# A change to a kernel

A Trainium2 kernel in raw Bass. Each change is traced through the code before it is run; then its result is given, and at the end why.

## The inputs

From the reference program:

~~~python
kernel_name = 'mk_rec_standalone_d1_rec_r8_fbc810'
_drawn_inputs = setup_inputs
def setup_inputs(seed: int=0):
    np.random.seed(seed)
    _w = jnp.asarray
    def _rec_inputs():
        import jax
        import jax.numpy as jnp
        _rk = jax.random.key(seed)
        r_target_key = -0.00154741 + 1.00114 * jax.random.normal(jax.random.fold_in(_rk, 1), (512, 64), jnp.float32)
        r_item_keys = -0.00010897 + 0.999902 * jax.random.normal(jax.random.fold_in(_rk, 2), (512, 200, 64), jnp.float32)
        r_item_values = 0.000157846 + 1.00013 * jax.random.normal(jax.random.fold_in(_rk, 3), (512, 200, 64), jnp.float32)
        r_mask = jax.random.randint(jax.random.fold_in(_rk, 4), (512, 200), 0, 2, jnp.int32)
        return (r_target_key, r_item_keys, r_item_values, r_mask)
    r_target_key, r_item_keys, r_item_values, r_mask = _rec_inputs()
    def _L0_rec_setup():
        import jax, jax.numpy as jnp
        import numpy as np
        B, L, D = (512, 200, 64)
        key = jax.random.key(seed)
        ks = jax.random.split(key, 7)
        target_key = jax.random.normal(ks[0], (B, D), dtype=jnp.float32)
        item_keys = jax.random.normal(ks[1], (B, L, D), dtype=jnp.float32)
        item_values = jax.random.normal(ks[2], (B, L, D), dtype=jnp.float32)
        mask = jax.random.randint(ks[3], (B, L), 0, 2, dtype=jnp.int32)
        scale = 1.0 / np.sqrt(D)
        W_target = jax.random.uniform(ks[4], (D, D), jnp.float32, -scale, scale)
        W_item = jax.random.uniform(ks[5], (D, D), jnp.float32, -scale, scale)
        W_value = jax.random.uniform(ks[6], (D, D), jnp.float32, -scale, scale)
        return {'target_key': target_key, 'item_keys': item_keys, 'item_values': item_values, 'mask': mask, 'W_target': W_target, 'W_item': W_item, 'W_value': W_value}
    _L0_rec_all = _L0_rec_setup()
    _L0_rec_in = {k: v for k, v in _L0_rec_all.items() if k in ('W_target', 'W_item', 'W_value')}
    del _L0_rec_all
    return {'r_target_key': r_target_key, 'r_item_keys': r_item_keys, 'r_item_values': r_item_values, 'r_mask': r_mask, 'L0_rec_W_target': _L0_rec_in['W_target'], 'L0_rec_W_item': _L0_rec_in['W_item'], 'L0_rec_W_value': _L0_rec_in['W_value']}
def setup_inputs(seed=0):
    import zlib
    import numpy as np
    out = dict(_drawn_inputs(seed))
    spreads = {}
    factors = {}
    for name, (base, spread) in spreads.items():
        noise = np.random.default_rng([zlib.crc32(name.encode()), seed]).standard_normal(out[name].shape)
        drawn = base * np.exp(spread * noise) if base else spread * noise
        out[name] = jnp.asarray(drawn.astype(out[name].dtype))
    for name, factor in factors.items():
        out[name] = (out[name] * factor).astype(out[name].dtype)
    return out
~~~

## The kernel

This version passes the check below.

~~~python
from contextlib import ExitStack
import concourse.bass as bass
from concourse import mybir
ALU = mybir.AluOpType
ACT = mybir.ActivationFunctionType
F32 = mybir.dt.float32
AX_X = mybir.AxisListType.X
P = 128
GRP = 4
GU = P // GRP
PAIRS = GU // 2
NT = 4
PAIRS_T = PAIRS // NT
FULL = 128
HALF = 64
EIGHTH = 8
HALVES = PAIRS // 2
HALVES_T = HALVES // NT
PITCH = GU + 2
PITCH_H = GU + 4
MASKED = 1.0e8
def masked_attention_kernel(nc, w_query, targets, w_value_cols, mask_rows, keys, values, out):
    B, D = out.shape
    L = mask_rows.shape[2]
    NBLK = B // P
    KB = L
    VB = 2 * D
    N_FULL = PAIRS_T * GRP
    N_HALF = HALVES_T * GRP
    KCOLS = N_FULL * KB
    VCOLS = (N_FULL + N_HALF + 1) * VB
    assert FULL + HALF + EIGHTH == L and 2 * D == P and B % P == 0
    CUT = N_FULL * VB
    out_blocks = out.rearrange("(n u) d -> n u d", u=P)
    with ExitStack() as ctx:
        def sb(name, shape, dt=F32):
            return ctx.enter_context(nc.sbuf_tensor(name, shape, dt))
        def psum(name, shape):
            return ctx.enter_context(nc.psum_tensor(name, shape, F32))
        def sem(name):
            return ctx.enter_context(nc.semaphore(name))
        key_ring = sb("key_ring", [P, NT, KCOLS])
        value_ring = sb("value_ring", [P, NT, VCOLS])
        w_query_sb = sb("w_query_sb", [D, 2, D])
        targets_sb = sb("targets_sb", [D, B])
        w_value_t = sb("w_value_t", [D, D])
        w_both = sb("w_both", [D, 2 * D])
        mask_sb = sb("mask_sb", [P, NBLK, L], mask_rows.dtype)
        mask_bias = sb("mask_bias", [P, NBLK, L])
        ident = sb("ident", [P, P])
        own_pair = sb("own_pair", [P, PAIRS, 2])
        pick = sb("pick", [P, 2, P])
        sta_query = sb("sta_query", [P, GRP, PAIRS, PITCH])
        sta_full = sb("sta_full", [P, GRP, PAIRS, PITCH])
        sta_half = sb("sta_half", [P, GRP, HALVES, PITCH_H])
        sta_eighth = sb("sta_eighth", [P, GRP, PAIRS, 2])
        biased = sb("biased", [P, L])
        neg_max = sb("neg_max", [P, 1])
        expd = sb("expd", [P, L])
        half_twice = sb("half_twice", [P, 2, HALF])
        eighth_again = sb("eighth_again", [P, PAIRS, EIGHTH])
        exp_sum = sb("exp_sum", [P, NBLK])
        inv_sum = sb("inv_sum", [P, NBLK])
        context = sb("context", [P, 2, D])
        context_t = sb("context_t", [D, P])
        result = sb("result", [P, NBLK, D])
        ps_query = psum("ps_query", [P, B])
        ps_scores = psum("ps_scores", [P, 512])
        ps_turn_full = psum("ps_turn_full", [P, 512])
        ps_turn_rest = psum("ps_turn_rest", [P, 512])
        ps_context = psum("ps_context", [P, 512])
        ps_small = psum("ps_small", [P, 512])
        ps_full_t = ps_turn_full[:, 0:P]
        ps_half_t = ps_turn_rest[:, 0:P]
        ps_eighth_t = ps_turn_rest[:, P:2 * P]
        ps_w_both = ps_small[0:D, 256:256 + 2 * D]
        ps_context_t = ps_small[0:D, 0:P]
        ps_project = ps_small[:, P:P + D]
        s_w_query = sem("s_w_query")
        s_targets = sem("s_targets")
        s_w_value = sem("s_w_value")
        s_mask = sem("s_mask")
        s_key = [sem(f"s_key{s}") for s in range(NT)]
        s_value = [sem(f"s_value{s}") for s in range(NT)]
        s_value_rest = sem("s_value_rest")
        s_key_used = sem("s_key_used")
        s_value_used = sem("s_value_used")
        s_fill = sem("s_fill")
        s_ident = sem("s_ident")
        s_pick = sem("s_pick")
        s_own = sem("s_own")
        s_query_zero = sem("s_query_zero")
        s_full_zero = sem("s_full_zero")
        s_half_zero = sem("s_half_zero")
        s_both = sem("s_both")
        s_both_copied = sem("s_both_copied")
        s_query = sem("s_query")
        s_sta_even = sem("s_sta_even")
        s_sta_odd = sem("s_sta_odd")
        s_mask_bias = sem("s_mask_bias")
        s_biased = sem("s_biased")
        s_neg_max = sem("s_neg_max")
        s_exp = sem("s_exp")
        s_half_twice = sem("s_half_twice")
        s_eighth_again = sem("s_eighth_again")
        s_inv_sum = sem("s_inv_sum")
        s_turn_full = sem("s_turn_full")
        s_turn_rest = sem("s_turn_rest")
        s_sta_full = sem("s_sta_full")
        s_sta_rest = sem("s_sta_rest")
        s_context = sem("s_context")
        s_context_t = sem("s_context_t")
        s_context_t_copied = sem("s_context_t_copied")
        s_project = sem("s_project")
        s_result = sem("s_result")
        s_stored = sem("s_stored")
        block = ctx.enter_context(nc.Block())
        @block.sync
        def _(sp):
            for n in range(NBLK):
                for s in range(NT):
                    if n > 0:
                        sp.wait_ge(s_key_used, NT * (n - 1) + s + 1)
                    sp.dma_start(key_ring[:, s, :], keys[n * NT + s]).then_inc(s_key[s], 16)
                for s in range(NT):
                    if n > 0:
                        sp.wait_ge(s_value_used, NT * (n - 1) + s + 1)
                    tile = values[n * NT + s]
                    if n == NBLK - 1 and s == NT - 1:
                        sp.dma_start(value_ring[:, s, 0:CUT], tile[:, 0:CUT]).then_inc(s_value[s], 16)
                        sp.dma_start(value_ring[:, s, CUT:], tile[:, CUT:]).then_inc(s_value_rest, 16)
                    else:
                        sp.dma_start(value_ring[:, s, :], tile).then_inc(s_value[s], 16)
        @block.gpsimd
        def _(pool):
            nc.gpsimd.memset(ident[:], 0.0).then_inc(s_fill, 1)
            pool.wait_ge(s_fill, 1)
            nc.gpsimd.affine_select(out=ident[:], in_=ident[:], compare_op=ALU.not_equal, fill=1.0, base=0,
                                    pattern=[[-1, P]], channel_multiplier=1).then_inc(s_ident, 1)
            nc.gpsimd.memset(own_pair[:], 1.0).then_inc(s_fill, 1)
            pool.wait_ge(s_fill, 2)
            nc.gpsimd.affine_select(out=own_pair[:], in_=own_pair[:], compare_op=ALU.is_ge, fill=0.0, base=0,
                                    pattern=[[-EIGHTH, PAIRS], [0, 2]], channel_multiplier=1).then_inc(s_fill, 1)
            pool.wait_ge(s_fill, 3)
            nc.gpsimd.affine_select(out=own_pair[:], in_=own_pair[:], compare_op=ALU.is_ge, fill=0.0,
                                    base=EIGHTH - 1, pattern=[[EIGHTH, PAIRS], [0, 2]],
                                    channel_multiplier=-1).then_inc(s_own, 1)
            nc.gpsimd.memset(sta_full[:], 0.0).then_inc(s_full_zero, 1)
            nc.gpsimd.memset(sta_half[:], 0.0).then_inc(s_half_zero, 1)
            nc.gpsimd.memset(pick[:], 0.0).then_inc(s_fill, 1)
            pool.wait_ge(s_fill, 4)
            for e in range(2):
                nc.gpsimd.affine_select(out=pick[:, e, e::2], in_=pick[:, e, e::2], compare_op=ALU.not_equal,
                                        fill=1.0, base=-e, pattern=[[-2, P // 2]],
                                        channel_multiplier=1).then_inc(s_pick, 1)
            for n in range(NBLK):
                pool.wait_ge(s_exp, n + 1)
                if n > 0:
                    pool.wait_ge(s_turn_rest, n)
                nc.gpsimd.tensor_copy(half_twice[:], expd[:, FULL:FULL + HALF].unsqueeze(1).to_broadcast([P, 2, HALF])) \
                    .then_inc(s_half_twice, 1)
        @block.scalar
        def _(act):
            act.dma_start(w_query_sb[:], w_query).then_inc(s_w_query, 16)
            act.dma_start(targets_sb[:], targets).then_inc(s_targets, 16)
            act.dma_start(mask_sb[:], mask_rows).then_inc(s_mask, 16)
            act.dma_start(w_value_t[:], w_value_cols).then_inc(s_w_value, 16)
            act.wait_ge(s_both, 1)
            nc.scalar.mul(w_both[:], ps_w_both, float(D) ** -0.5).then_inc(s_both_copied, 1)
            def place_odd_queries(n):
                if n == 0:
                    act.wait_ge(s_query_zero, 1)
                    act.wait_ge(s_query, 1)
                else:
                    act.wait_ge(s_query, 2)
                    act.wait_ge(s_key_used, NT * n)
                users = ps_query[D:P, n * P:(n + 1) * P].rearrange("p (g i e) -> p g i e", g=GRP, e=2)
                nc.scalar.copy(sta_query[D:P, :, :, 1], users[:, :, :, 1]).then_inc(s_sta_odd, 1)
            def exponentials(n):
                act.wait_ge(s_neg_max, n + 1)
                if n > 0:
                    act.wait_ge(s_turn_full, n)
                    act.wait_ge(s_half_twice, n)
                    act.wait_ge(s_eighth_again, n)
                nc.scalar.activation(expd[:], biased[:], ACT.Exp, bias=neg_max[:, 0:1], scale=1.0,
                                     accum_out=exp_sum[:, n:n + 1]).then_inc(s_exp, 1)
            def place_full(n):
                if n == 0:
                    act.wait_ge(s_full_zero, 1)
                act.wait_ge(s_turn_full, n + 1)
                nc.scalar.copy(sta_full[:, :, :, 0:2], ps_full_t.rearrange("p (g i e) -> p g i e", g=GRP, e=2)) \
                    .then_inc(s_sta_full, 1)
            def turn_context(n):
                act.wait_ge(s_context_t, n + 1)
                nc.scalar.copy(context_t[:], ps_context_t).then_inc(s_context_t_copied, 1)
            def finish(n):
                act.wait_ge(s_project, n + 1)
                act.wait_ge(s_inv_sum, n + 1)
                nc.scalar.activation(result[:, n, :], ps_project, ACT.Copy, scale=inv_sum[:, n:n + 1]) \
                    .then_inc(s_result, 1)
                act.wait_ge(s_result, n + 1)
                act.dma_start(out_blocks[n], result[:, n, :]).then_inc(s_stored, 16)
            place_odd_queries(0)
            for n in range(NBLK):
                if n > 0:
                    turn_context(n - 1)
                    finish(n - 1)
                exponentials(n)
                place_full(n)
                if n < NBLK - 1:
                    place_odd_queries(n + 1)
            turn_context(NBLK - 1)
            finish(NBLK - 1)
            act.wait_ge(s_stored, 16 * NBLK)
        @block.vector
        def _(dve):
            nc.vector.memset(sta_query[:], 0.0).then_inc(s_query_zero, 1)
            def place_even_queries(n):
                if n == 0:
                    dve.wait_ge(s_query_zero, 1)
                    dve.wait_ge(s_query, 1)
                else:
                    dve.wait_ge(s_query, 2)
                    dve.wait_ge(s_key_used, NT * n)
                users = ps_query[0:D, n * P:(n + 1) * P].rearrange("p (g i e) -> p g i e", g=GRP, e=2)
                nc.vector.tensor_copy(sta_query[0:D, :, :, 0], users[:, :, :, 0]).then_inc(s_sta_even, 1)
            def shift(n):
                dve.wait_ge(s_key_used, NT * (n + 1))
                if n == 0:
                    dve.wait_ge(s_mask_bias, 1)
                else:
                    dve.wait_ge(s_exp, n)
                nc.vector.tensor_tensor(biased[:], ps_scores[:, 0:L], mask_bias[:, n, :], ALU.add) \
                    .then_inc(s_biased, 1)
                dve.wait_ge(s_biased, n + 1)
                nc.vector.tensor_reduce(neg_max[:], biased[:], AX_X, ALU.max, negate=True).then_inc(s_neg_max, 1)
            def repeat_eighth(n):
                dve.wait_ge(s_exp, n + 1)
                if n > 0:
                    dve.wait_ge(s_turn_rest, n)
                nc.vector.tensor_copy(eighth_again[:],
                                      expd[:, FULL + HALF:L].unsqueeze(1).to_broadcast([P, PAIRS, EIGHTH])) \
                    .then_inc(s_eighth_again, 1)
            def place_rest(n):
                if n == 0:
                    dve.wait_ge(s_half_zero, 1)
                    dve.wait_ge(s_own, 1)
                dve.wait_ge(s_turn_rest, n + 1)
                halves = ps_half_t.rearrange("p (g h e) -> p g h e", g=GRP, e=4)
                nc.vector.tensor_copy(sta_half[0:HALF, :, :, 0:2], halves[0:HALF, :, :, 0:2]).then_inc(s_sta_rest, 1)
                nc.vector.tensor_copy(sta_half[HALF:P, :, :, 2:4], halves[HALF:P, :, :, 2:4]).then_inc(s_sta_rest, 1)
                nc.vector.tensor_tensor(
                    sta_eighth[:].rearrange("p g i e -> p g (i e)"), ps_eighth_t.rearrange("p (g m) -> p g m", g=GRP),
                    own_pair[:].rearrange("p i e -> p (i e)").unsqueeze(1).to_broadcast([P, GRP, GU]),
                    ALU.mult).then_inc(s_sta_rest, 1)
            def invert_sum(n):
                dve.wait_ge(s_exp, n + 1)
                nc.vector.reciprocal(inv_sum[:, n:n + 1], exp_sum[:, n:n + 1]).then_inc(s_inv_sum, 1)
            def take_context(n):
                dve.wait_ge(s_value_used, NT * (n + 1))
                if n > 0:
                    dve.wait_ge(s_context_t, n)
                nc.vector.tensor_copy(context[:], ps_context[:, 0:VB].rearrange("p (e d) -> p e d", e=2)) \
                    .then_inc(s_context, 1)
            place_even_queries(0)
            dve.wait_ge(s_mask, 16)
            nc.vector.tensor_scalar(mask_bias[:], mask_sb[:], -1.0, MASKED, ALU.add, ALU.mult).then_inc(s_mask_bias, 1)
            for n in range(NBLK):
                shift(n)
                repeat_eighth(n)
                place_rest(n)
                invert_sum(n)
                if n < NBLK - 1:
                    place_even_queries(n + 1)
                take_context(n)
        @block.tensor
        def _(pe):
            pe.wait_ge(s_w_query, 16)
            nc.tensor.matmul(ps_w_both, w_query_sb[:, 0, :],
                             w_query_sb[:, 1, :].unsqueeze(1).to_broadcast([D, 2, D]),
                             start=True, stop=True).then_inc(s_both, 1)
            pe.wait_ge(s_both_copied, 1)
            pe.wait_ge(s_targets, 16)
            nc.tensor.matmul(ps_query[:, 0:P], w_both[:], targets_sb[:, 0:P], start=True, stop=True) \
                .then_inc(s_query, 1)
            def window(sta, pitch, g, i):
                return sta[:, g].rearrange("p i c -> p (i c)")[:, i * GU:(i + 1) * GU]
            def score(n, s):
                pe.wait_ge(s_key[s], 16 * (n + 1))
                if s == 0:
                    pe.wait_ge(s_sta_even, n + 1)
                    pe.wait_ge(s_sta_odd, n + 1)
                    if n > 0:
                        pe.wait_ge(s_biased, n)
                for k in range(PAIRS_T):
                    for g in range(GRP):
                        c = (k * GRP + g) * KB
                        last = nc.tensor.matmul(
                            ps_scores[g * GU:(g + 1) * GU, 0:L], window(sta_query, PITCH, g, s * PAIRS_T + k),
                            key_ring[:, s, c:c + KB], start=s == 0 and k == 0,
                            stop=s == NT - 1 and k == PAIRS_T - 1)
                last.then_inc(s_key_used, 1)
            def turn_weights(n):
                if n == 0:
                    pe.wait_ge(s_ident, 1)
                pe.wait_ge(s_exp, n + 1)
                nc.tensor.transpose(ps_full_t, expd[:, 0:FULL], ident[:]).then_inc(s_turn_full, 1)
                if n > 0:
                    pe.wait_ge(s_sta_rest, 3 * n)
                pe.wait_ge(s_half_twice, n + 1)
                nc.tensor.transpose(ps_half_t, half_twice[:].rearrange("p r l -> p (r l)"), ident[:])
                pe.wait_ge(s_eighth_again, n + 1)
                nc.tensor.transpose(ps_eighth_t, eighth_again[:].rearrange("p r l -> p (r l)"), ident[:]) \
                    .then_inc(s_turn_rest, 1)
            def weigh(n, s):
                pe.wait_ge(s_value[s], 16 * (n + 1))
                if s == 0:
                    pe.wait_ge(s_sta_full, n + 1)
                    if n > 0:
                        pe.wait_ge(s_context, n)
                for k in range(PAIRS_T):
                    for g in range(GRP):
                        c = (k * GRP + g) * VB
                        nc.tensor.matmul(ps_context[g * GU:(g + 1) * GU, 0:VB],
                                         window(sta_full, PITCH, g, s * PAIRS_T + k), value_ring[:, s, c:c + VB],
                                         start=s == 0 and k == 0, stop=False)
                if s == 0:
                    pe.wait_ge(s_sta_rest, 3 * (n + 1))
                if n == NBLK - 1 and s == NT - 1:
                    pe.wait_ge(s_value_rest, 16)
                c = (N_FULL + N_HALF) * VB
                nc.tensor.matmul(ps_context[s * GU:(s + 1) * GU, 0:VB],
                                 sta_eighth[:, s].rearrange("p i e -> p (i e)"), value_ring[:, s, c:c + VB],
                                 start=False, stop=False)
                for k in range(HALVES_T):
                    for g in range(GRP):
                        c = (N_FULL + k * GRP + g) * VB
                        last = nc.tensor.matmul(
                            ps_context[g * GU:(g + 1) * GU, 0:VB], window(sta_half, PITCH_H, g, s * HALVES_T + k),
                            value_ring[:, s, c:c + VB], start=False, stop=s == NT - 1 and k == HALVES_T - 1)
                last.then_inc(s_value_used, 1)
            def pick_context(n):
                if n == 0:
                    pe.wait_ge(s_pick, 2)
                pe.wait_ge(s_context, n + 1)
                nc.tensor.matmul(ps_context_t, context[:, 0, :], pick[:, 0, :], start=True, stop=False)
                nc.tensor.matmul(ps_context_t, context[:, 1, :], pick[:, 1, :], start=False, stop=True) \
                    .then_inc(s_context_t, 1)
            def project(n):
                if n == 0:
                    pe.wait_ge(s_w_value, 16)
                else:
                    pe.wait_ge(s_result, n)
                pe.wait_ge(s_context_t_copied, n + 1)
                nc.tensor.matmul(ps_project, context_t[:], w_value_t[:], start=True, stop=True).then_inc(s_project, 1)
            for n in range(NBLK):
                for s in range(NT):
                    score(n, s)
                    if n == 0 and s == 0:
                        nc.tensor.matmul(ps_query[:, P:B], w_both[:], targets_sb[:, P:B], start=True, stop=True) \
                            .then_inc(s_query, 1)
                    if n > 0 and s == 0:
                        pick_context(n - 1)
                    if n > 0 and s == 1:
                        project(n - 1)
                turn_weights(n)
                for s in range(NT):
                    weigh(n, s)
            pick_context(NBLK - 1)
            project(NBLK - 1)
def kernel(**inputs):
    import numpy as np
    import concourse.bacc as bacc
    from concourse.bass_utils import run_bass_kernel_spmd
    target, mask = np.asarray(inputs["r_target_key"]), np.asarray(inputs["r_mask"])
    B, L = mask.shape
    D = target.shape[1]
    NBLK = B // P
    tiles = NBLK * NT
    k = np.asarray(inputs["r_item_keys"]).reshape(NBLK, GRP, NT, PAIRS_T, 2, L, D)
    k = k.transpose(0, 2, 4, 6, 3, 1, 5).reshape(tiles, P, PAIRS_T * GRP * L)
    v = np.asarray(inputs["r_item_values"]).reshape(NBLK, GRP, PAIRS, 2, L, D)
    full = v[..., 0:FULL, :].reshape(NBLK, GRP, NT, PAIRS_T, 2, FULL, D)
    full = full.transpose(0, 2, 5, 3, 1, 4, 6).reshape(tiles, P, PAIRS_T * GRP * 2 * D)
    half = v[..., FULL:FULL + HALF, :].reshape(NBLK, GRP, NT, HALVES_T, 2, 2, HALF, D)
    half = half.transpose(0, 2, 4, 6, 3, 1, 5, 7).reshape(tiles, P, HALVES_T * GRP * 2 * D)
    eighth = v[..., FULL + HALF:L, :].transpose(0, 1, 2, 4, 3, 5).reshape(tiles, P, 2 * D)
    arrays = {
        "w_query": np.stack([inputs["L0_rec_W_target"], inputs["L0_rec_W_item"]], axis=1),
        "targets": target.T,
        "w_value_cols": np.asarray(inputs["L0_rec_W_value"]).T,
        "mask_rows": mask.reshape(NBLK, P, L).transpose(1, 0, 2),
        "keys": k,
        "values": np.concatenate([full, half, eighth], axis=2),
    }
    arrays = {name: np.ascontiguousarray(a) for name, a in arrays.items()}
    nc = bacc.Bacc("TRN2", target_bir_lowering=False, num_devices=1)
    args = [nc.dram_tensor(name, a.shape, mybir.dt.from_np(a.dtype), kind="ExternalInput").ap()
            for name, a in arrays.items()]
    out = nc.dram_tensor("out", target.shape, F32, kind="ExternalOutput").ap()
    masked_attention_kernel(nc, *args, out)
    r = run_bass_kernel_spmd(nc, [arrays], core_ids=[0])
    return r.results[0]["out"]
~~~

## The check

Each version is built for the chip and then run in the instruction-level simulator with its race detector on. The run must end, and the outputs must be finite and agree with the reference within bounds. A version can fail by a data race, a semaphore race, a deadlock, NaN or inf, wrong values, a read of memory that it has not written, or a refusal by the build. The simulator fills memory that was never written with NaN and refuses most reads of bytes that still belong to an earlier tile.

## Change 1, to the kernel above

~~~diff
--- before.py
+++ after.py
@@ -19,6 +19,7 @@
 PITCH = GU + 2
 PITCH_H = GU + 4
 MASKED = 1.0e8
+CHAINS = 2
 def masked_attention_kernel(nc, w_query, targets, w_value_cols, mask_rows, keys, values, out):
     B, D = out.shape
     L = mask_rows.shape[2]
@@ -27,7 +28,8 @@
     VB = 2 * D
     N_FULL = PAIRS_T * GRP
     N_HALF = HALVES_T * GRP
-    KCOLS = N_FULL * KB
+    DT = D // NT
+    KCOLS = DT * KB
     VCOLS = (N_FULL + N_HALF + 1) * VB
     assert FULL + HALF + EIGHTH == L and 2 * D == P and B % P == 0
     CUT = N_FULL * VB
@@ -44,16 +46,17 @@
         w_query_sb = sb("w_query_sb", [D, 2, D])
         targets_sb = sb("targets_sb", [D, B])
         w_value_t = sb("w_value_t", [D, D])
-        w_both = sb("w_both", [D, 2 * D])
+        w_both = sb("w_both", [D, D])
         mask_sb = sb("mask_sb", [P, NBLK, L], mask_rows.dtype)
         mask_bias = sb("mask_bias", [P, NBLK, L])
         ident = sb("ident", [P, P])
         own_pair = sb("own_pair", [P, PAIRS, 2])
         pick = sb("pick", [P, 2, P])
-        sta_query = sb("sta_query", [P, GRP, PAIRS, PITCH])
+        query = sb("query", [P, NBLK, D])
         sta_full = sb("sta_full", [P, GRP, PAIRS, PITCH])
         sta_half = sb("sta_half", [P, GRP, HALVES, PITCH_H])
         sta_eighth = sb("sta_eighth", [P, GRP, PAIRS, 2])
+        half_biased = sb("half_biased", [P, L])
         biased = sb("biased", [P, L])
         neg_max = sb("neg_max", [P, 1])
         expd = sb("expd", [P, L])
@@ -64,8 +67,8 @@
         context = sb("context", [P, 2, D])
         context_t = sb("context_t", [D, P])
         result = sb("result", [P, NBLK, D])
-        ps_query = psum("ps_query", [P, B])
-        ps_scores = psum("ps_scores", [P, 512])
+        ps_query = psum("ps_query", [P, NBLK, D])
+        ps_chain = [psum(f"ps_chain{c}", [P, 512]) for c in range(CHAINS)]
         ps_turn_full = psum("ps_turn_full", [P, 512])
         ps_turn_rest = psum("ps_turn_rest", [P, 512])
         ps_context = psum("ps_context", [P, 512])
@@ -73,7 +76,7 @@
         ps_full_t = ps_turn_full[:, 0:P]
         ps_half_t = ps_turn_rest[:, 0:P]
         ps_eighth_t = ps_turn_rest[:, P:2 * P]
-        ps_w_both = ps_small[0:D, 256:256 + 2 * D]
+        ps_w_both = ps_small[0:D, 256:256 + D]
         ps_context_t = ps_small[0:D, 0:P]
         ps_project = ps_small[:, P:P + D]
         s_w_query = sem("s_w_query")
@@ -83,20 +86,19 @@
         s_key = [sem(f"s_key{s}") for s in range(NT)]
         s_value = [sem(f"s_value{s}") for s in range(NT)]
         s_value_rest = sem("s_value_rest")
-        s_key_used = sem("s_key_used")
         s_value_used = sem("s_value_used")
         s_fill = sem("s_fill")
         s_ident = sem("s_ident")
         s_pick = sem("s_pick")
         s_own = sem("s_own")
-        s_query_zero = sem("s_query_zero")
         s_full_zero = sem("s_full_zero")
         s_half_zero = sem("s_half_zero")
         s_both = sem("s_both")
         s_both_copied = sem("s_both_copied")
         s_query = sem("s_query")
-        s_sta_even = sem("s_sta_even")
-        s_sta_odd = sem("s_sta_odd")
+        s_query_copied = sem("s_query_copied")
+        s_term = sem("s_term")
+        s_half_biased = sem("s_half_biased")
         s_mask_bias = sem("s_mask_bias")
         s_biased = sem("s_biased")
         s_neg_max = sem("s_neg_max")
@@ -120,7 +122,7 @@
             for n in range(NBLK):
                 for s in range(NT):
                     if n > 0:
-                        sp.wait_ge(s_key_used, NT * (n - 1) + s + 1)
+                        sp.wait_ge(s_term, D * (n - 1) + (s + 1) * DT)
                     sp.dma_start(key_ring[:, s, :], keys[n * NT + s]).then_inc(s_key[s], 16)
                 for s in range(NT):
                     if n > 0:
@@ -167,15 +169,10 @@
             act.dma_start(w_value_t[:], w_value_cols).then_inc(s_w_value, 16)
             act.wait_ge(s_both, 1)
             nc.scalar.mul(w_both[:], ps_w_both, float(D) ** -0.5).then_inc(s_both_copied, 1)
-            def place_odd_queries(n):
-                if n == 0:
-                    act.wait_ge(s_query_zero, 1)
-                    act.wait_ge(s_query, 1)
-                else:
-                    act.wait_ge(s_query, 2)
-                    act.wait_ge(s_key_used, NT * n)
-                users = ps_query[D:P, n * P:(n + 1) * P].rearrange("p (g i e) -> p g i e", g=GRP, e=2)
-                nc.scalar.copy(sta_query[D:P, :, :, 1], users[:, :, :, 1]).then_inc(s_sta_odd, 1)
+            for n in range(2):
+                act.wait_ge(s_query, n + 1)
+                blocks = slice(n, n + 1 if n == 0 else NBLK)
+                nc.scalar.copy(query[:, blocks, :], ps_query[:, blocks, :]).then_inc(s_query_copied, 1)
             def exponentials(n):
                 act.wait_ge(s_neg_max, n + 1)
                 if n > 0:
@@ -200,38 +197,43 @@
                     .then_inc(s_result, 1)
                 act.wait_ge(s_result, n + 1)
                 act.dma_start(out_blocks[n], result[:, n, :]).then_inc(s_stored, 16)
-            place_odd_queries(0)
             for n in range(NBLK):
                 if n > 0:
                     turn_context(n - 1)
                     finish(n - 1)
                 exponentials(n)
                 place_full(n)
-                if n < NBLK - 1:
-                    place_odd_queries(n + 1)
             turn_context(NBLK - 1)
             finish(NBLK - 1)
             act.wait_ge(s_stored, 16 * NBLK)
         @block.vector
         def _(dve):
-            nc.vector.memset(sta_query[:], 0.0).then_inc(s_query_zero, 1)
-            def place_even_queries(n):
-                if n == 0:
-                    dve.wait_ge(s_query_zero, 1)
-                    dve.wait_ge(s_query, 1)
-                else:
-                    dve.wait_ge(s_query, 2)
-                    dve.wait_ge(s_key_used, NT * n)
-                users = ps_query[0:D, n * P:(n + 1) * P].rearrange("p (g i e) -> p g i e", g=GRP, e=2)
-                nc.vector.tensor_copy(sta_query[0:D, :, :, 0], users[:, :, :, 0]).then_inc(s_sta_even, 1)
+            def add_terms(n, s):
+                dve.wait_ge(s_key[s], 16 * (n + 1))
+                if s == 0:
+                    dve.wait_ge(s_query_copied, 1 if n == 0 else 2)
+                for j in range(DT):
+                    d = s * DT + j
+                    chain = ps_chain[d % CHAINS][:, 0:L]
+                    items, scale = key_ring[:, s, j * L:(j + 1) * L], query[:, n, d:d + 1]
+                    if d < CHAINS:
+                        if n > 0:
+                            dve.wait_ge(s_half_biased if d == 0 else s_biased, n)
+                        last = nc.vector.tensor_scalar(chain, items, scale, None, ALU.mult)
+                    else:
+                        dve.wait_ge(s_term, n * D + d - CHAINS + 1)
+                        last = nc.vector.scalar_tensor_tensor(chain, items, scale, chain, ALU.mult, ALU.add)
+                    last.then_inc(s_term, 1)
             def shift(n):
-                dve.wait_ge(s_key_used, NT * (n + 1))
+                dve.wait_ge(s_term, D * (n + 1))
                 if n == 0:
                     dve.wait_ge(s_mask_bias, 1)
                 else:
                     dve.wait_ge(s_exp, n)
-                nc.vector.tensor_tensor(biased[:], ps_scores[:, 0:L], mask_bias[:, n, :], ALU.add) \
-                    .then_inc(s_biased, 1)
+                nc.vector.tensor_tensor(half_biased[:], ps_chain[0][:, 0:L], mask_bias[:, n, :], ALU.add) \
+                    .then_inc(s_half_biased, 1)
+                dve.wait_ge(s_half_biased, n + 1)
+                nc.vector.tensor_tensor(biased[:], ps_chain[1][:, 0:L], half_biased[:], ALU.add).then_inc(s_biased, 1)
                 dve.wait_ge(s_biased, n + 1)
                 nc.vector.tensor_reduce(neg_max[:], biased[:], AX_X, ALU.max, negate=True).then_inc(s_neg_max, 1)
             def repeat_eighth(n):
@@ -262,44 +264,33 @@
                     dve.wait_ge(s_context_t, n)
                 nc.vector.tensor_copy(context[:], ps_context[:, 0:VB].rearrange("p (e d) -> p e d", e=2)) \
                     .then_inc(s_context, 1)
-            place_even_queries(0)
             dve.wait_ge(s_mask, 16)
             nc.vector.tensor_scalar(mask_bias[:], mask_sb[:], -1.0, MASKED, ALU.add, ALU.mult).then_inc(s_mask_bias, 1)
             for n in range(NBLK):
+                for s in range(NT):
+                    add_terms(n, s)
                 shift(n)
                 repeat_eighth(n)
                 place_rest(n)
                 invert_sum(n)
-                if n < NBLK - 1:
-                    place_even_queries(n + 1)
-                take_context(n)
+                if n > 0:
+                    take_context(n - 1)
+            take_context(NBLK - 1)
         @block.tensor
         def _(pe):
             pe.wait_ge(s_w_query, 16)
-            nc.tensor.matmul(ps_w_both, w_query_sb[:, 0, :],
-                             w_query_sb[:, 1, :].unsqueeze(1).to_broadcast([D, 2, D]),
-                             start=True, stop=True).then_inc(s_both, 1)
+            nc.tensor.matmul(ps_w_both, w_query_sb[:, 0, :], w_query_sb[:, 1, :], start=True, stop=True) \
+                .then_inc(s_both, 1)
             pe.wait_ge(s_both_copied, 1)
             pe.wait_ge(s_targets, 16)
-            nc.tensor.matmul(ps_query[:, 0:P], w_both[:], targets_sb[:, 0:P], start=True, stop=True) \
-                .then_inc(s_query, 1)
+            nc.tensor.matmul(ps_query[:, 0], targets_sb[:, 0:P], w_both[:], start=True, stop=True).then_inc(s_query, 1)
+            pe.wait_ge(s_query_copied, 1)
+            for n in range(1, NBLK):
+                last = nc.tensor.matmul(ps_query[:, n], targets_sb[:, n * P:(n + 1) * P], w_both[:],
+                                        start=True, stop=True)
+            last.then_inc(s_query, 1)
             def window(sta, pitch, g, i):
                 return sta[:, g].rearrange("p i c -> p (i c)")[:, i * GU:(i + 1) * GU]
-            def score(n, s):
-                pe.wait_ge(s_key[s], 16 * (n + 1))
-                if s == 0:
-                    pe.wait_ge(s_sta_even, n + 1)
-                    pe.wait_ge(s_sta_odd, n + 1)
-                    if n > 0:
-                        pe.wait_ge(s_biased, n)
-                for k in range(PAIRS_T):
-                    for g in range(GRP):
-                        c = (k * GRP + g) * KB
-                        last = nc.tensor.matmul(
-                            ps_scores[g * GU:(g + 1) * GU, 0:L], window(sta_query, PITCH, g, s * PAIRS_T + k),
-                            key_ring[:, s, c:c + KB], start=s == 0 and k == 0,
-                            stop=s == NT - 1 and k == PAIRS_T - 1)
-                last.then_inc(s_key_used, 1)
             def turn_weights(n):
                 if n == 0:
                     pe.wait_ge(s_ident, 1)
@@ -354,18 +345,13 @@
                 pe.wait_ge(s_context_t_copied, n + 1)
                 nc.tensor.matmul(ps_project, context_t[:], w_value_t[:], start=True, stop=True).then_inc(s_project, 1)
             for n in range(NBLK):
+                turn_weights(n)
                 for s in range(NT):
-                    score(n, s)
-                    if n == 0 and s == 0:
-                        nc.tensor.matmul(ps_query[:, P:B], w_both[:], targets_sb[:, P:B], start=True, stop=True) \
-                            .then_inc(s_query, 1)
+                    weigh(n, s)
                     if n > 0 and s == 0:
                         pick_context(n - 1)
                     if n > 0 and s == 1:
                         project(n - 1)
-                turn_weights(n)
-                for s in range(NT):
-                    weigh(n, s)
             pick_context(NBLK - 1)
             project(NBLK - 1)
 def kernel(**inputs):
@@ -377,8 +363,8 @@
     D = target.shape[1]
     NBLK = B // P
     tiles = NBLK * NT
-    k = np.asarray(inputs["r_item_keys"]).reshape(NBLK, GRP, NT, PAIRS_T, 2, L, D)
-    k = k.transpose(0, 2, 4, 6, 3, 1, 5).reshape(tiles, P, PAIRS_T * GRP * L)
+    k = np.asarray(inputs["r_item_keys"]).reshape(NBLK, P, L, NT, D // NT)
+    k = k.transpose(0, 3, 1, 4, 2).reshape(tiles, P, D // NT * L)
     v = np.asarray(inputs["r_item_values"]).reshape(NBLK, GRP, PAIRS, 2, L, D)
     full = v[..., 0:FULL, :].reshape(NBLK, GRP, NT, PAIRS_T, 2, FULL, D)
     full = full.transpose(0, 2, 5, 3, 1, 4, 6).reshape(tiles, P, PAIRS_T * GRP * 2 * D)
~~~

### Trace

1. The hunks in order.
   - `CHAINS = 2`; `KCOLS = DT * KB` with `DT = D // NT`.
   - `w_both` shrinks to [D, D]; `sta_query` goes; `query` [P, NBLK, D] and `half_biased` [P, L] arrive.
   - `ps_query` becomes [P, NBLK, D]; `ps_scores` becomes two `ps_chain` tensors; `ps_w_both` is narrowed.
   - Semaphores `s_key_used`, `s_query_zero`, `s_sta_even` and `s_sta_odd` go; `s_query_copied`, `s_term` and `s_half_biased` arrive.
   - SP: key reload waits on `s_term`.
   - ACT: two copies into `query`; `place_odd_queries` removed; loop otherwise kept.
   - DVE: `sta_query` memset and `place_even_queries` removed; `add_terms` added; `shift` sums two chains; `take_context` delayed by one block.
   - PE: queries have users on partitions; `score` removed; `pick_context(n - 1)` and `project(n - 1)` now sit after `weigh(n, 0)` and `weigh(n, 1)`.
   - Host: keys packed as [tiles, user, dim within tile, item].

2. Sizes. B = 512, NBLK = 4, D = 64, DT = 16. KCOLS = 16 * 200 = 3200, as before (N_FULL = 16). The host tile has D // NT * L = 3200 columns, so the DMA shapes match. `sta_query` took 4*16*34*4 = 8704 bytes per partition; `query` takes 1024 and `half_biased` 800. SBUF shrinks. `ps_query` is 4*64*4 = 1024 bytes, one bank; with two chains and four others, seven tensors fit the eight banks of the Trainium skill's PSUM page.

3. Does the query come out right? `ps_w_both` = W_target.T @ W_item, [i, j]. The second matmul has stationary `targets_sb[:, 0:P]` [i, u] and moving `w_both` [i, j], giving [u, j]. ACT copies block 0 after `s_query` 1. PE holds blocks 1 to 3 behind `pe.wait_ge(s_query_copied, 1)`, so no PE write meets the ACT read in that bank. ACT's second copy waits for `s_query` 2, which the last matmul (n = 3) increments; matmuls complete in program order. Blocks 1:4 are then complete. Closed.

4. Are the DVE chains ordered? For n = 0: d = 0 and d = 1 write the chains with `tensor_scalar`. d = 2 waits `s_term` >= 0 + 2 - 2 + 1 = 1, so term 0 has finished. d = 17 waits 16, so term 15, the same chain, is done. d = 63 waits 62, which covers term 61. For n = 1, d = 0 waits `s_half_biased` >= 1 and d = 1 waits `s_biased` >= 1: both readers of the chains are over. `shift` waits 64*(n+1), hence all terms.

5. Operand legality there: `scalar_tensor_tensor` reads items from SBUF, a [P, 1] SBUF scalar and one PSUM tensor. The PSUM page allows one tensor input from PSUM; output is fp32. The two adds in `shift` each have one PSUM input as well. All start at partition 0, so no quadrant mismatch arises.

6. Key ring reuse. SP before keys of block 1, slot 0 waits `s_term` >= 0 + 16; slot 3 waits 64. Terms of slot s end at (s+1)*16, so each slot is read out first. Each next DMA on `s_key[s]` follows a DVE read that itself waited for the earlier 16. No shared in-flight count.

7. Value of the score: key column j*L within tile s belongs to dimension s*16 + j for user row p. The host reshape (NBLK, P, L, NT, 16), transposed (0, 3, 1, 4, 2), gives tile n*4+s, user, j, item. This agrees with `query[:, n, d:d + 1]`. Closed.

8. `half_biased` is rewritten in block n+1 after its reader finished: `dve.wait_ge(s_biased, n + 1)` stands before the reduce. `biased` and `neg_max` are guarded by `dve.wait_ge(s_exp, n)`.

9. Do the moved PE calls still meet the ACT order? ACT in block n > 0 runs `turn_context(n - 1)`, `finish(n - 1)`, then `exponentials(n)`. Block 0 first: ACT waits `s_neg_max` 1, DVE supplies it, ACT raises `s_exp` to 1. PE `turn_weights(0)` passes once `half_twice` and `eighth_again` exist; ACT `place_full(0)` passes; PE runs `weigh(0, 0..3)` and `s_value_used` reaches 4. With n = 0 neither `pick_context` nor `project` is called.

10. Block 1 on PE. The first call is `turn_weights(1)`, whose wait is `pe.wait_ge(s_exp, n + 1)`, so 2. Only after it and `weigh(1, 0)` comes `pick_context(0)`, the first increment of `s_context_t`.

11. Block 1 on ACT. The first call is `turn_context(0)`: `act.wait_ge(s_context_t, n + 1)`, so 1. `exponentials(1)`, the sole increment taking `s_exp` to 2, is queued behind it. PE needs ACT's `s_exp` 2 before it can give `s_context_t` 1; ACT needs `s_context_t` 1 before it can give `s_exp` 2. Both streams are in order. In the earlier version, `pick_context(0)` followed `score(1, 0)` and came before `turn_weights(1)`, which broke this cycle; the removal of `score` took that place away.

12. Could another engine supply either value? `s_exp` is incremented only in `exponentials`, `s_context_t` only in `pick_context`. DVE in block 1 completes `add_terms(1, ...)` and `shift(1)`, setting `s_neg_max` to 2, then stops in `repeat_eighth(1)` at `s_exp` >= 2. It never reaches `take_context(0)`, so `s_context` stays 0 as well: a second missing input for `pick_context(0)`. Pool stops at `s_exp` >= 2 also. SP goes on to block 1's values after `s_value_used`, then stops at block 2, slot 3 or earlier on a later count.

13. SP correction: block 2 key reloads wait `s_term` 80 to 128, which DVE's block 1 does reach, so all four are issued. SP stops at block 2's values, which need `s_value_used` 5. The cycle is untouched.

14. Anything sooner? The block 0 accesses examined are ordered: `ps_query` by `s_query_copied`, chains by `s_term`, `expd` by `s_exp`. Masks, `own_pair`, `pick` and the zero fills retain their writers and waits. No removed semaphore has a remaining use. The new calls' operands look acceptable to the build.

15. Weighing: the ACT/PE cycle at block 1 depends on no timing and is met on every schedule, with no earlier race or illegal operand found. The forecast is a run that stops with ACT at `s_context_t` >= 1 and PE at `s_exp` >= 2.

Verdict before the run: it deadlocks (chance of passing: 2 in 100).

### Result

The version deadlocked.

~~~text
DeadlockException: Deadlock detected!
simulate(): machine quiescent with 8 timeline(s) still parked — deadlock:
  Core 0: ACT waits for PE, PE waits for ACT.
  Core 0: ACT is stuck at I-160 (TensorCopy, kernel.py:192): s_context_t (Sem138) is 0 and must be >= 1. PE I-982 (Matmult, kernel.py:338) would add 1, but comes 32 instructions after I-944, where PE is stuck; 3 more instructions would add to it.
  Core 0: PE is stuck at I-944 (Matmult, kernel.py:298): s_exp (Sem129) is 1 and must be >= 2. ACT I-170 (Activation, kernel.py:182) would add 1, but comes 6 instructions after I-160, where ACT is stuck; 2 more instructions would add to it.
  Core 0: DVE is stuck at I-502 (EventSemaphore, just before kernel.py:243): s_exp (Sem129) is 1 and must be >= 2. ACT I-170 (Activation, kernel.py:182) would add 1, but comes 6 instructions after I-160, where ACT is stuck; 2 more instructions would add to it.
  Core 0: PL is stuck at I-134 (EventSemaphore, just before kernel.py:162): s_exp (Sem129) is 1 and must be >= 2. ACT I-170 (Activation, kernel.py:182) would add 1, but comes 6 instructions after I-160, where ACT is stuck; 2 more instructions would add to it.
  Core 0: SP is stuck at I-85 (DMACopy, kernel.py:135): s_value_used (Sem113) is 4 and must be >= 5. PE I-978 (Matmult, kernel.py:329) would add 1, but comes 29 instructions after I-944, where PE is stuck; 11 more instructions would add to it.
~~~

## Trying a fix

Steps 10 to 12 found it: ACT I-160 needs `s_context_t` 1, PE I-944 needs `s_exp` 2. With the orders of PE and DVE left as they are, ACT must run `exponentials(n)` and `place_full(n)` first; moving PE alone leaves DVE's `take_context(0)` behind `s_exp`. `pick_context(3)` then needs `s_result` 3, since `finish(2)` reads its bank.

~~~diff
--- before.py
+++ after.py
@@ -199,9 +199,9 @@
                 act.dma_start(out_blocks[n], result[:, n, :]).then_inc(s_stored, 16)
             for n in range(NBLK):
+                exponentials(n)
+                place_full(n)
                 if n > 0:
                     turn_context(n - 1)
                     finish(n - 1)
-                exponentials(n)
-                place_full(n)
             turn_context(NBLK - 1)
             finish(NBLK - 1)
@@ -334,4 +334,6 @@
                 if n == 0:
                     pe.wait_ge(s_pick, 2)
+                else:
+                    pe.wait_ge(s_result, n)
                 pe.wait_ge(s_context, n + 1)
                 nc.tensor.matmul(ps_context_t, context[:, 0, :], pick[:, 0, :], start=True, stop=False)
~~~

`exponentials(1)` needs only block 1's maximum and block 0's transposes, so `s_exp` reaches 2, DVE reaches `take_context(0)`, and PE reaches `pick_context(0)`. The new wait asks for `finish(n - 1)`, whose `project(n - 1)` stands earlier on PE, so it closes no cycle. It keeps the last `pick_context` off the `ps_small` bank while ACT reads `ps_project`. The remaining risk is a fault in the DVE chains of blocks 1 to 3, which never finished before; their waits look complete. Chance of passing: 91 in 100.

The patched version passed the check.

The run confirms that the two hunks together end the deadlock; it was not run on a chip, and no run tested the `s_result` wait alone. The patch cures the cycle, but ACT now finishes block n - 1 behind block n's exponentials. The forecast errs twice: `exponentials(1)` also waits on `s_half_twice` and `s_eighth_again`, and block 1's DVE chains had finished, as DVE was parked in `repeat_eighth(1)`.

## Why change 1 failed

Each engine's queue runs in order, so no wait may stand ahead of the increment that its partner needs first; the order of calls in the code decides this. Before the change, `pick_context(n - 1)` followed `score(n, 0)`, ahead of `turn_weights(n)`, and `take_context(n)` stood in block n.

A chip would hang too (not run): the code fixes each queue's order, and the Trainium skill's page on debugging hangs lists unsatisfiable semaphore waits as a cause.

The trace in hindsight. Steps 10 and 11 decided it and hold. Step 12 rightly added that `take_context(0)` is also behind the cycle. Its loose "stops at block 2, slot 3 or earlier" is settled by step 13: all four block 2 key loads are issued, and SP stops at block 2's values. The failing run said nothing about hazards it never reached; the patched version ran all four blocks and showed none.

To carry over. When a stage is removed from one engine's loop and calls that were placed between its steps move, write out each engine's in-order list for the second iteration and check that no wait stands ahead of an increment that its partner needs before it can give the value waited for. When the cure reorders a queue, recheck every iteration, the last included, for accesses to the same memory, such as one PSUM bank, that the old order kept apart.
